# A change to a kernel

A Trainium2 kernel in raw Bass. Each change is traced through the code before it is run; then its result is given, and at the end why.

## The inputs

From the reference program:

~~~python
kernel_name = 'mk_gnn_preln_d4_gnn_r32_960b0e'
~~~

The reference program's inputs, by name, type and shape:

~~~text
x: float32 [3125, 64]
src: int32 [50000]
dst: int32 [50000]
edge_attr_32: float32 [50000, 32]
edge_type_16: int32 [50000]
edge_type_8: int32 [50000]
L0_gnn_weight: float32 [16, 64, 64]
L1_gnn_W_l: float32 [64, 64]
L1_gnn_b_l: float32 [64]
L1_gnn_W_r: float32 [64, 64]
L2_gnn_w1: float32 [160, 64]
L2_gnn_b1: float32 [64]
L2_gnn_w2: float32 [64, 64]
L2_gnn_b2: float32 [64]
L2_gnn_w3: float32 [128, 64]
L2_gnn_b3: float32 [64]
L2_gnn_w4: float32 [64, 64]
L2_gnn_b4: float32 [64]
L2_gnn_gamma: float32 [64]
L2_gnn_beta: float32 [64]
L3_gnn_rule_ids: int32 [4]
L3_gnn_W_r: float32 [8, 64, 64]
L3_gnn_Wq_w: float32 [64, 64]
L3_gnn_Wq_bias: float32 [64]
L3_gnn_Wk_w: float32 [192, 64]
L3_gnn_Wk_bias: float32 [64]
L3_gnn_rule_emb: float32 [32, 64]
L3_gnn_bias: float32 [64]
L3_gnn_ln_g: float32 [64]
L3_gnn_ln_b: float32 [64]
~~~

## The kernel

This version passes the check below. Parts that the changes do not touch are left out, as marked.

~~~python
import concourse.bass as bass
from concourse import mybir
from contextlib import ExitStack
P = 128
SG = 8
def network(nc, a, out, N, E):
    fp32, i32, bf16 = mybir.dt.float32, mybir.dt.int32, mybir.dt.bfloat16
    ALU, ACT = mybir.AluOpType, mybir.ActivationFunctionType
    AX = mybir.AxisListType.X
    PE_ = mybir.EngineType.PE
    SP_ = mybir.EngineType.SP
    DVE_, ACT_ = mybir.EngineType.DVE, mybir.EngineType.Activation
    D = a["x"].shape[1]
    ED = a["edge_attr_32"].shape[1]
    R0 = a["L0_gnn_weight"].shape[0]
    R3 = a["L3_gnn_W_r"].shape[0]
    NR = a["L3_gnn_rule_ids"].shape[0]
    TE = -(-E // P)
    TN = -(-N // P)
    SLOTS = -(-(TE + TN - 1) // (2 * SG)) * 2 * SG
    G = SLOTS // SG
    SC = -(-SLOTS // P)
    NT = TN + 1
    assert NT % 2 == 0 and SLOTS - (TE + TN - 1) <= 1 and G % 2 == 0
    M = NT // 2
    C = NT * D
# ... lines 27 to 30 left out
    with ctx:
# ... lines 32 to 41 left out
        table1_d = dram("table1", (NT * P, D))
        table2_d = dram("table2", (NT * P, D))
        table3_d = dram("table3", (NT * P, R3 * 2 * D))
# ... lines 45 to 47 left out
        W = D + 1
        PIECES = (16, 16, 12, 8)
        FIRST = [sum(PIECES[:c]) for c in range(len(PIECES))]
        START = [SG * f for f in FIRST]
        ROWS_OF = [SG * n for n in PIECES]
        flat = sb("flat", [P, SLOTS * D])
        values = flat[:, 0:2 * P * W].rearrange("p (s d) -> p s d", d=W)
        taken = [0]
        def early(rows_, shape, dt=fp32):
# ... lines 57 to 59 left out
            x = flat[0:rows_, taken[0]:taken[0] + n]
            taken[0] += n
            assert taken[0] <= SLOTS * (D - 3)
            if dt != fp32:
                x = x.bitcast(dt)
            if len(shape) == 1:
                return x
# ... lines 67 to 72 stand in the diff
        iota_slot = sb("iota_slot", [P, SC])
        iota_tile = sb("iota_tile", [P, SC])
        iota_p = sb("iota_p", [P, 1])
        iota_node = sb("iota_node", [P, NT])
        zeros = sb("zeros", [P, 512])
        fill_i = early(1, [2 * P], i32)
        zero_i = early(1, [P], i32)
# ... lines 80 to 90 left out
        wr3 = sb("wr3", [P, R3, D])
# ... lines 92 to 96 left out
        rule_ids = sb("rule_ids", [NR, 1], i32)
        rule_rows = sb("rule_rows", [NR, D])
        ruleT = sb("ruleT", [D, NR])
        key_rule = sb("key_rule", [P, NR])
        rel_sum = sb("rel_sum", [P, R3])
        rel_key = sb("rel_key", [P, R3, D])
# ... lines 103 to 117 left out
        tile_idx1 = early(P, [TE], i32)
        tile_idx3 = sb("tile_idx3", [P, TE], i32)
# ... lines 120 to 124 left out
        uvT = sb("uvT", [P, 3 * C])
# ... lines 126 to 139 left out
        TG = -(-TE // SG)
        TRING = PLACES // SG
# ... lines 142 to 145 left out
        oh = sb("oh", [P, 2, SG, P])
# ... lines 147 to 163 left out
        ps = ctx.enter_context(nc.psum_tensor("ps", [P, 4096], fp32))
        acc = ps[:, 0:2048]
# ... lines 166 to 179 left out
        assert TN % CH == 0 and src_oh_at + BINS * BIN <= taken[0] and (2 * PICK + PICK) * P <= M * P
        src_oh = flat[:, src_oh_at:src_oh_at + BINS * BIN].bitcast(bf16).rearrange("p (q t k) -> p q t k", q=BINS, t=CH)
# ... lines 182 to 187 left out
        drop = sb("drop", [1, 1])
        drop_b = sb("drop_b", [P, 1])
        rescale = sb("rescale", [P, NT])
# ... lines 191 to 197 stand in the diff
        wqk = early(P, [2 * NR])
        bqk = early(P, [NR])
        b23 = early(P, [D])
# ... lines 201 to 205 left out
        assert 8 < M <= 16 and M * P + 2 * NR * M <= 2048
        def pair(name):
            return paired[:, PAIRS.index(name), :]
# ... lines 209 to 211 left out
        assert all((SHIFT + PITCH * n) // 512 == (SHIFT + PITCH * n + W - 1) // 512 for n in range(NT)) and SHIFT + PITCH * NT <= 2048
        mixed = acc[:, SHIFT:SHIFT + PITCH * NT].rearrange("p (t d) -> p t d", d=PITCH)
        QR = D + NR
# ... lines 215 to 217 left out
        KEPT = (PIECES[LAST - 1] * SG) * W
        assert KEPT + WIDE - W + ROWS_OF[LAST] * WIDE <= 2 * P * W
        padded = flat[:, KEPT + WIDE - W:KEPT + WIDE - W + ROWS_OF[LAST] * WIDE]
# ... lines 221 to 223 left out
        assert ASIDE <= WIDE - W and all(room_of(n) // 512 == (room_of(n) + WIDE - 1) // 512 for n in range(NT))
# ... lines 225 to 231 left out
        S = {}
        def s(name):
            if name not in S:
                S[name] = sem(name)
            return S[name]
        for name in ("init", "const", "scratch", "x_in", "weights", "dst_in", "dve"):
            s(name)
        tile_gat = [s(f"tiles_gathered{b}") for b in range(TRING)]
# ... lines 240 to 244 left out
        assert G % RING == 0
# ... lines 246 to 252 left out
        def slot_places(engine, g):
            return loaded(engine, slot_row[0:1, g, 1, :], (PLACES - 1) * W)
        def slot_places3(engine, g):
            return loaded(engine, slot_row[0:1, g, 2, :], (PLACES - 1) * 2 * D)
        def tiles_in(k):
            return min(SG, TE - k * SG)
# ... lines 259 to 270 stand in the diff
            for g in range(G):
                step(g, g % RING, G - g)
        BIG, FAR = 1e38, 2.0 ** 20
        def chunk(eng, c, step):
            for lg in range(PIECES[c]):
                step(FIRST[c] + lg, lg, lg % RING, PIECES[c] - lg)
        def summed(c, lg, left):
# ... lines 278 to 281 left out
            if c == 2:
                once = PIECES[c] - RING
                return [FIRST[c - 1] + lg] if lg < once else [FIRST[c - 1] + once + 2 * (lg - once) + k for k in range(2)]
            return [FIRST[c - 1] + 2 * lg + k for k in range(2)] if 2 * lg < PIECES[c - 1] else []
        def half_of(c, lg, b, left, k):
            return b % 2 if c < 2 or (c == 2 and left > RING) else k
        assert PIECES == (16, 16, 12, 8) and sum(PIECES) == G and SC == 4 and RING == 4
# ... lines 289 to 293 left out
        for q in range(2):
            hf = slice(q * D, (q + 1) * D)
# ... lines 296 to 318 left out
        def _(sp):
# ... lines 320 to 327 left out
            for j, name in enumerate(("src", "edge_type_16", "edge_type_8")):
                sp.dma_start(tile_pack[:, j, 0:SC - 1, :], a[name][0:(SC - 1) * P * P].rearrange("(c p k) -> p c k", p=P, k=P)).then_inc(s("tiles_in"), 16)
                sp.dma_start(tile_pack[0:TE - 1 - (SC - 1) * P, j, SC - 1, :],
                             a[name][(SC - 1) * P * P:full].rearrange("(p k) -> p k", k=P)).then_inc(s("tiles_in"), 16)
                sp.dma_start(tile_pack[TE - 1 - (SC - 1) * P:TE - (SC - 1) * P, j, SC - 1, 0:ELAST], a[name][full:E].unsqueeze(0)).then_inc(s("tiles_in"), 16)
            dflat = dst_d.rearrange("t k -> (t k)")
            sp.dma_start(dflat[1:E + 1].rearrange("(p k) -> p k", k=E // 16), a["dst"].rearrange("(p k) -> p k", k=E // 16)).then_inc(s("scratch"), 16)
            for j, name in enumerate(("src", "dst", "edge_type_16", "edge_type_8")):
                sp.dma_start(pack_d[0:TE - 1, j * P:(j + 1) * P], a[name][0:full].rearrange("(t k) -> t k", k=P)).then_inc(s("scratch"), 16)
                sp.dma_start(pack_d[TE - 1:TE, j * P:j * P + ELAST], a[name][full:E].unsqueeze(0)).then_inc(s("scratch"), 16)
# ... lines 338 to 341 left out
            def table_out(l, n, b, table):
                sp.wait_ge(s("tabA"), NT * l + n + 1)
                sp.wait_ge(s("tabB"), NT * l + n + 1)
                sp.dma_start(table[bass.ds(n * P, P), :], stage[:, b, :]).then_inc(tab[b], 16)
# ... lines 346 to 353 left out
            sp.dma_start(ea_d[E:TE * P, :].rearrange("n d -> (n d)").unsqueeze(0), zeros[0:1, :].unsqueeze(1).broadcast_to([1, (TE * P - E) * ED // 512, 512])).then_inc(s("ea_scratch"), 16)
# ... lines 355 to 364 left out
            def plain_table(src_, table, signal, count):
                for k, (t0, t1) in enumerate(HALVES):
                    sp.wait_ge(s(signal), count + k)
                    sp.dma_start(table[t0 * P:t1 * P, :].rearrange("(t p) d -> p t d", p=P), part(src_, t0, t1)).then_inc(s("plain_table_out"), 16)
            def src_in(q, b):
                first = (q + 1) * 2 * SG + 2 * SG - PICK
                sp.dma_start(src_row[:, b], src_d[first:first + PICK, :].rearrange("t k -> (t k)").unsqueeze(0).broadcast_to([P, PICK * P])).then_inc(srcs[b], 16)
# ... lines 372 to 374 left out
            plain_table(h[:], table1_d, "h", 3)
# ... lines 376 to 378 left out
            plain_table(u, table2_d, "plain_table", 1)
# ... lines 380 to 382 left out
            def drow_in(k, g, b):
                sp.wait_ge(s("ohT"), k * G + g + 1)
                sp.dma_start(drow[:, b], drel_d[bass.ds(g * SG, SG), :].rearrange("t k -> (t k)").unsqueeze(0).broadcast_to([P, SG * P])
                             .rearrange("p (s k) -> p s k", s=SG)).then_inc(drows[b], 16)
            sp.wait_ge(s("ea_slot_out"), 16 * SC)
# ... lines 388 to 393 stand in the diff
            sp.wait_ge(s("x_done"), 1)
            sp.dma_start(out[0:HALVES[0][1] * P, :].rearrange("(t p) d -> p t d", p=P), part(xs, *HALVES[0])).then_inc(s("stored"), 16)
            sp.wait_ge(s("x_done"), 2)
# ... lines 397 to 400 left out
        def _(pool):
            nc.gpsimd.iota(iota_n[:], pattern=[[1, P]], base=0, channel_multiplier=0, allow_small_or_imprecise_dtypes=True).then_inc(s("const"), 1)
# ... lines 403 to 407 left out
            nc.gpsimd.memset(ident[:], 0.0).then_inc(s("ident0"), 1)
            pool.wait_ge(s("ident0"), 1)
            nc.gpsimd.affine_select(out=ident[:], in_=ident[:], compare_op=ALU.not_equal, fill=1.0, base=0,
# ... lines 411 to 413 left out
            pool.dma_start(dflat[0:1].unsqueeze(0), fill_i[0:1, 0:1]).then_inc(s("scratch_fill"), 16)
            pool.dma_start(dflat[E + 1:(TE + 1) * P].unsqueeze(0), fill_i[0:1, 0:(TE + 1) * P - E - 1]).then_inc(s("scratch_fill"), 16)
# ... lines 416 to 419 left out
            for c in range(SC):
                n = min(P, SLOTS - START[c])
                at_ = bass.IndirectOffsetOnAxis(ap=slot_ti[0:n, c:c + 1], axis=0)
# ... lines 423 to 433 stand in the diff
                if g >= TRING:
                    pool.wait_ge(s("used"), g - TRING + 3 + 3)
                gather_tiles(0, g, table0_d.rearrange("n (r d) -> (n r) d", d=D), lambda p: got0[:, p, 0:D], tile_idx0)
                if g in TAKE_EA:
# ... lines 438 to 441 left out
                    nc.gpsimd.indirect_dma_start(ea_rows[0:ROWS_OF[c], :], None, ea_d.rearrange("(t e) d -> t (e d)", e=P),
                                                 bass.IndirectOffsetOnAxis(ap=slot_ti[0:ROWS_OF[c], c:c + 1], axis=0)).then_inc(s("ea_taken"), 16)
            pool.wait_ge(s("weights"), NW)
            nc.gpsimd.indirect_dma_start(rule_rows[:], None, a["L3_gnn_rule_emb"][:, :],
                                         bass.IndirectOffsetOnAxis(ap=rule_ids[:, 0:1], axis=0)).then_inc(s("rule_rows"), 16)
            pool.wait_ge(s("plain_table_out"), 32)
            for g in range(TG):
                if g >= TRING:
                    pool.wait_ge(s("used"), G + g - TRING + 3 + 3)
                gather_tiles(1, g, table1_d[:, :], lambda p: got0[:, p, 0:D], tile_idx1)
            pool.wait_ge(s("plain_table_out"), 64)
            for g in range(TG):
# ... lines 454 to 462 stand in the diff
                    pool.wait_ge(s("qn"), 4)
                if k >= TRING:
                    pool.wait_ge(s("scored"), k - TRING + 3 + 3)
                    pool.wait_ge(s("values"), k - TRING + 3 + 1)
                gather_tiles(3, k, table3_d.rearrange("n (r d) -> (n r) d", d=2 * D), lambda p: got3[:, p, :], tile_idx3)
        @block.vector
        def _(dve):
            V = nc.vector
            chain = [0]
            def link(ins):
                chain[0] += 1
                ins.then_inc(s("dve"), 1)
                dve.wait_ge(s("dve"), chain[0])
# ... lines 476 to 482 left out
            def stage_free(eng, l, n):
                before = l * len(range(n % 4, NT, 4)) + n // 4
                if before:
                    eng.wait_ge(tab[n % 4], 16 * before)
            def table_half(n):
                dve.wait_ge(s("tab_ps"), 2 * n + 1)
                stage_free(dve, 0, n)
                V.tensor_copy(stage[:, n % 4, 0:512], acc[:, (n % 2) * 1024:(n % 2) * 1024 + 512]).then_inc(s("tabA"), 1)
            sums, squares = [0], [0]
            def centred(x, t0, t1):
                link(V.tensor_reduce(mean[:, t0:t1], part(x, t0, t1), AX, ALU.add))
                link(V.tensor_scalar(mean[:, t0:t1], mean[:, t0:t1], 1.0 / D, None, ALU.mult))
                V.tensor_tensor(part(v, t0, t1), part(x, t0, t1), mean[:, t0:t1].unsqueeze(2).broadcast_to([P, t1 - t0, D]), ALU.subtract).then_inc(s("centred"), 1)
            def deviation(between=None):
# ... lines 497 to 500 left out
                V.tensor_scalar(var[:], var[:], 1.0 / D, EPS, ALU.mult, ALU.add).then_inc(s("var"), 1)
# ... lines 502 to 508 left out
            def rectified():
                deviation()
                for t0, t1 in HALVES:
                    V.scalar_tensor_tensor(part(h, t0, t1), part(v, t0, t1), 0.0, each(std, t0, t1), ALU.max, ALU.mult).then_inc(s("h"), 1)
# ... lines 513 to 531 left out
            V.tensor_scalar(slot_n128[:], slot_n[:], float(P), None, ALU.mult).then_inc(s("slot_t"), 1)
# ... lines 533 to 537 left out
            dve.wait_ge(s("tiles_in"), 16 * 9)
# ... lines 539 to 568 left out
            def segment_bounds():
# ... lines 570 to 585 left out
                V.tensor_reduce(low_T[:], aux[0:2 * SC, 1024:1024 + P], AX, ALU.min).then_inc(s("bounds"), 1)
# ... lines 587 to 599 left out
            def onehots(g, b):
                for j in range(SG):
                    last = V.tensor_scalar(oh[:, b, j, :], iota_n[:], drel[:, bass.ds(g * SG + j, 1)], None, ALU.is_equal)
                last.then_inc(s("oh"), 1)
            def onehots_T(k, g, b):
                dve.wait_ge(drows[b], (k * G // 2 + 1) * 16 + (g - b) * 8)
                V.tensor_scalar(ohT[:, b], drow[:, b], iota_p[:, 0:1], None, ALU.is_equal).then_inc(s("ohT"), 1)
# ... lines 607 to 621 left out
            def picked(q, b):
                dve.wait_ge(s("src_used"), BINS + TN // CH * (q + 1))
                first = ((q + 1) * 2 * SG + 2 * SG - PICK) % PLACES
                V.tensor_reduce(got0[:, first:first + PICK, 0:D], picked_ps[b].rearrange("p k a d -> p k d a"), AX, ALU.add).then_inc(s("picked"), 1)
# ... lines 626 to 645 left out
            def blocks(name, ps_):
                for q in range(2):
                    hf = slice(q * D, (q + 1) * D)
# ... lines 649 to 654 left out
            V.tensor_reduce(rel_sum[:], wr3[:], AX, ALU.add).then_inc(s("rel_sum"), 1)
# ... lines 656 to 671 left out
            for q in range(2):
                hf = slice(q * D, (q + 1) * D)
# ... lines 674 to 681 left out
            for q in range(2):
                hf = slice(q * D, (q + 1) * D)
# ... lines 684 to 704 left out
            for t0, t1 in HALVES:
                V.tensor_tensor(part(u, t0, t1), part(tiles(acc), t0, t1), each(rcnt, t0, t1), ALU.mult).then_inc(s("u"), 1)
# ... lines 707 to 717 left out
            for k, (t0, t1) in enumerate(HALVES):
                dve.wait_ge(s("node_mm"), 5 + k)
                V.tensor_copy(part(u, t0, t1), part(tiles(acc), t0, t1)).then_inc(s("plain_table"), 1)
# ... lines 721 to 723 left out
            for k, (t0, t1) in enumerate(HALVES):
                dve.wait_ge(s("node_mm"), 9 + k)
                V.tensor_tensor(part(pre2, t0, t1), part(pre2, t0, t1), part(tiles(acc), t0, t1), ALU.add).then_inc(s("update_in"), 1)
# ... lines 727 to 735 left out
            def step2(g, b, left):
# ... lines 737 to 739 left out
                if g < TG:
                    tiles_landed(dve, 2, g)
                place = slot_places(DVE_, g)
                for j in range(SG):
                    last = V.tensor_tensor(msg[:, b % 2, j, :], eb[b % 2][:, j * D:(j + 1) * D], got[:, bass.ds(place[j], D)], ALU.add)
# ... lines 745 to 750 left out
            V.tensor_copy(part(u, t0, t1), part(tiles(acc), t0, t1)).then_inc(s("u"), 1)
            for k, (t0, t1) in enumerate(HALVES):
                dve.wait_ge(s("node_mm"), 13 + k)
                V.tensor_tensor(part(v, t0, t1), part(tiles(acc), t0, t1), part(pre2, t0, t1), ALU.add).then_inc(s("silu_in"), 1)
            for k, (t0, t1) in enumerate(HALVES):
                dve.wait_ge(s("node_mm"), 15 + k)
                V.tensor_tensor(part(v, t0, t1), part(tiles(acc), t0, t1), part(h, t0, t1), ALU.add).then_inc(s("centred"), 1)
            deviation(lambda: link(V.tensor_tensor(v, v, row("L2_gnn_gamma"), ALU.mult)))
            for t0, t1 in HALVES:
                link(V.tensor_tensor(part(v, t0, t1), part(v, t0, t1), each(std, t0, t1), ALU.mult))
# ... lines 761 to 766 stand in the diff
                V.tensor_tensor(stage[:, n % 4, :].rearrange("p (r q d) -> p r q d", q=2, d=D)[:, :, 1, :],
                                aux[:, n * D:(n + 1) * D].unsqueeze(1).broadcast_to([P, R3, D]), rel_key[:], ALU.add).then_inc(s("tabA"), 1)
            for k, (t0, t1) in enumerate(HALVES):
                dve.wait_ge(s("node_mm"), 19 + k)
# ... lines 771 to 783 stand in the diff
                V.tensor_copy(rule_e[:, lg * SG:(lg + 1) * SG, :].rearrange(both_halves, q=2), qr_ps[g % 2][:, :, :, D:QR])
                for j in range(SG):
                    last = V.tensor_tensor(msg[:, 0, j, :], qr_ps[g % 2][:, j // 4, j % 4, 0:D], flat[:, bass.ds(place[j] + (RING3 + D), D)], ALU.mult)
                last.then_inc(s("prod"), 1)
                dve.wait_ge(s("prod"), g + 3)
                V.tensor_reduce(base[:, g * SG:(g + 1) * SG], msg[:, 0], AX, ALU.add).then_inc(s("scored"), 1)
            def weights_of(w, b):
                dve.wait_ge(s("used"), 3 * G + w + 1)
                for j in range(SG):
                    last = V.tensor_scalar(oh[:, b % 2, j, :], iota_n[:], drel[:, bass.ds(w * SG + j, 1)], base[:, bass.ds(w * SG + j, 1)], ALU.is_equal, ALU.mult)
                last.then_inc(s("oh"), 1)
            def last_weights_of(k):
                w = FIRST[LAST] + k
                dve.wait_ge(s("used"), 3 * G + (w + 1 if k < 2 else FIRST[LAST] + 2 if k < 4 else w - 1))
                for j in range(SG):
                    last = V.tensor_scalar((oh, ohT)[k % 4 // 2][:, k % 2, j, :], iota_n[:], drel[:, bass.ds(w * SG + j, 1)], base[:, bass.ds(w * SG + j, 1)], ALU.is_equal, ALU.mult)
                last.then_inc(s("oh"), 1)
            def step3(c):
                def step(g, lg, b, left):
                    if left > 1:
                        before3(g + 1, (b + 1) % 2)
# ... lines 805 to 810 stand in the diff
                dve.wait_ge(s("sm_ps"), 4 * c + 1)
                link(V.tensor_tensor(top[0:n], room[0][0:n, 0:P], valid[0:n, c, :], ALU.min))
                link(V.tensor_tensor_scan(fore[0:n], seg_start[0:n, c, :], top[0:n], -BIG, ALU.add, ALU.max))
# ... lines 814 to 831 left out
                V.tensor_tensor(prob[:, 0:n, :], rule_e[:, 0:n, :], scores.unsqueeze(2).broadcast_to([P, n, NR]), ALU.add)
                link(V.tensor_tensor(prob_m[:, 0:n, :], rule_e[:, 0:n, :], room[0][:, 0:n].unsqueeze(2).broadcast_to([P, n, NR]), ALU.add))
# ... lines 834 to 836 left out
                link(V.tensor_reduce(scores, prob[:, 0:n, :], AX, ALU.add))
                if c == LAST:
                    last_weights_of(0)
                if c:
                    dve.wait_ge(s("drop_ps"), c)
                    link(V.tensor_copy(drop_b[:], room[1][:, 0:1]))
                    link(V.scalar_tensor_tensor(rescale[:], held[:, 0, c - 1, :], drop_b[:, 0:1], held[:, 1, c - 1, :], ALU.mult, ALU.add))
                    dve.wait_ge(s("used"), 2 + 3 * G + FIRST[c])
                    link(V.tensor_tensor(mixed[:, :, 0:W], mixed[:, :, 0:W], rescale[:].unsqueeze(2).broadcast_to([P, NT, W]), ALU.mult))
                else:
                    link(V.memset(values[:, :, D:W], 1.0))
                dve.sem_inc(s("mixed"), 1)
            dve.sem_inc(s("scored"), 2)
# ... lines 850 to 855 stand in the diff
                last_weights_of(k)
            dve.wait_ge(s("used"), 2 + 4 * G)
            link(V.tensor_scalar(den[:], mixed[:, :, D], 1e-30, None, ALU.max))
            link(V.reciprocal(den[:], den[:]))
            for t0, t1 in HALVES:
                link(V.tensor_tensor(part(v, t0, t1), mixed[:, t0:t1, 0:D], each(den, t0, t1), ALU.mult))
                V.tensor_tensor(part(v, t0, t1), part(v, t0, t1), row("L3_gnn_bias", t0, t1), ALU.add).then_inc(s("centred"), 1)
            deviation(lambda: link(V.tensor_tensor(v, v, row("L3_gnn_ln_g"), ALU.mult)))
            for t0, t1 in HALVES:
                link(V.tensor_tensor(part(v, t0, t1), part(v, t0, t1), each(std, t0, t1), ALU.mult))
# ... lines 866 to 868 left out
        def _(act):
            A = nc.scalar
            roots, moved, squares = [0], [0], [0]
            def root():
                for t0, t1 in HALVES:
                    squares[0] += 1
                    act.wait_ge(s("centred"), squares[0])
                    A.activation(part(u, t0, t1), part(v, t0, t1), ACT.Square).then_inc(s("squared"), 1)
                roots[0] += 1
                act.wait_ge(s("var"), roots[0])
                A.activation(std[:], var[:], ACT.Sqrt).then_inc(s("std"), 1)
            def take_transposed(dest):
                for m in range(0, M, 4):
                    n = min(4, M - m)
                    act.wait_ge(s("T_ps"), moved[0] + 1)
                    A.copy(dest[:, m:m + n, :], tp[moved[0] % 2][:, 0:n * P].rearrange("p (m k) -> p m k", m=n)).then_inc(s("T_sb"), 1)
# ... lines 885 to 891 left out
            for n in range(NT):
# ... lines 893 to 896 left out
                if n >= EARLY:
                    act.wait_ge(s("tab_ps"), 2 * n + 1)
                    A.copy(stage[:, n % 4, 0:512], acc[:, at_:at_ + 512]).then_inc(s("tabA"), 1)
                act.wait_ge(s("tab_ps"), 2 * n + 2)
                A.copy(stage[:, n % 4, 512:1024], acc[:, at_ + 512:at_ + 1024]).then_inc(s("tabB"), 1)
# ... lines 902 to 921 left out
            for k, (t0, t1) in enumerate(HALVES):
                act.wait_ge(s("elu_in"), 1 + k)
                A.activation(part(v, t0, t1), part(v, t0, t1), ACT.Exp).then_inc(s("elu_exp"), 1)
            root()
            take_transposed(hT)
            def take_ea(g, b):
                act.wait_ge(s("eaT_ps"), g + 3)
                act.wait_ge(s("eb_ps"), g + 1)
                A.copy(eaT[:, b % 2], tp[b % 2][:, 0:2 * P].rearrange("p (q k) -> p q k", q=2)).then_inc(s("eaT_sb"), 1)
            def step2(g, b, left):
# ... lines 932 to 934 left out
                A.activation(msg[:, b % 2], msg[:, b % 2], ACT.Silu).then_inc(s("silu"), 1)
# ... lines 936 to 940 left out
            A.copy(part(u, t0, t1), part(tiles(acc), t0, t1)).then_inc(s("u_second"), 1)
            take_transposed(uT)
            for k, (t0, t1) in enumerate(HALVES):
                act.wait_ge(s("silu_in"), 1 + k)
                A.activation(part(u, t0, t1), part(v, t0, t1), ACT.Silu).then_inc(s("silu_out"), 1)
# ... lines 946 to 948 left out
            take_transposed(hT)
            for n in range(NT):
                act.wait_ge(s("tab_ps"), 2 * NT + n + 1)
# ... lines 952 to 962 stand in the diff
                        to = padded_rows[:, lg * SG:(lg + 1) * SG, 0:D]
                    else:
                        to = values[:, START[c] % (2 * P) + lg * SG:START[c] % (2 * P) + (lg + 1) * SG, 0:D]
# ... lines 966 to 971 stand in the diff
                if c == LAST:
                    act.wait_ge(s("used"), 2 + 3 * G + FIRST[LAST - 1])
                    A.copy(flat[:, KEPT:KEPT + WIDE - W], zeros[:, 0:WIDE - W])
# ... lines 975 to 980 stand in the diff
                    A.activation(drop[:], drop[:], ACT.Exp, scale=float(D) ** -0.5).then_inc(s("drop"), 1)
                A.activation(prob[:, 0:n, :], prob[:, 0:n, :], ACT.Exp, scale=float(D) ** -0.5).then_inc(s("exp_out"), 1)
            root()
        @block.tensor
        def _(pe):
# ... lines 986 to 995 left out
            for c in range(SC):
                last = T.matmul(aux[:, 1024 + c * P:1024 + (c + 1) * P], reach[:, c:c + 1].broadcast_to([P, P]), ident[:], start=True, stop=True)
            last.then_inc(s("reach_row"), 1)
            def node_transposes(src, *ready):
                for m in range(0, M, 4):
# ... lines 1001 to 1004 left out
                    for j in range(m, min(M, m + 4)):
                        last = T.transpose(tp[moved[0] % 2][:, (j - m) * P:(j - m + 1) * P], part(src, 2 * j, 2 * j + 2).rearrange("p t d -> p (t d)"), ident[:])
# ... lines 1007 to 1018 left out
            def table_ps(l, n):
                hf = slice((n % 2) * D, (n % 2) * D + D)
                lhs = hT[hf, n // 2, :]
                if l == 0:
                    at_ = (n % 2) * 1024
                    for r, freed in enumerate(("tabA", "tabB")):
                        if n >= 2:
                            pe.wait_ge(s(freed), n - 1)
                        T.matmul(acc[:, at_ + 512 * r:at_ + 512 * r + 512], lhs, w0[hf].rearrange("p r d -> p (r d)")[:, 512 * r:512 * r + 512], start=True, stop=True).then_inc(s("tab_ps"), 1)
                else:
                    if n >= 4:
                        pe.wait_ge(s("tabB"), NT + n - 3)
                    T.matmul(acc[:, (n % 4) * 512:(n % 4) * 512 + 512], lhs, wr3[hf].rearrange("p r d -> p (r d)"), start=True, stop=True).then_inc(s("tab_ps"), 1)
            def clear_sums():
                for c in range(4):
                    T.matmul(acc[:, 512 * c:512 * c + 512], zeros[:, 0:P], zeros[:], start=True, stop=True, skip_group_check=True)
# ... lines 1035 to 1050 left out
            def gathered_sums(l):
                pitch, shift, width = ((PITCH, SHIFT, W), (D, 0, D))[l]
                def step(g, b, left):
# ... lines 1054 to 1056 left out
                    place = slot_places(PE_, g)
                    pe.wait_ge(s("oh"), l * G + g + 1)
# ... lines 1059 to 1103 left out
            T.transpose(aux[0:2 * SC, 1024:1024 + P], lows[:], ident[:]).then_inc(s("bounds_ps"), 1)
            pe.wait_ge(s("bounds"), 2)
            T.matmul(aux[:, 1536:1536 + 2 * SC], low_T[:].broadcast_to([2 * SC, P]), ident[0:2 * SC, 0:2 * SC], start=True, stop=True).then_inc(s("bounds_ps"), 1)
# ... lines 1107 to 1124 left out
            T.matmul(aux[:, 1664:1664 + NR], wk3[:].rearrange("p q d -> p (q d)"), ruleT[:], start=True, stop=True).then_inc(s("prep_ps"), 1)
            pe.wait_ge(s("prep"), 2)
            T.matmul(aux[:, 1024:1024 + NR], wqT, key_rule[:], start=True, stop=True)
            T.matmul(aux[:, 1024 + NR:1024 + 2 * NR], bq_col.broadcast_to([D, P]), key_rule[0:D, :], start=True, stop=True).then_inc(s("prep_ps"), 1)
# ... lines 1129 to 1137 left out
            pe.wait_ge(s("plain_table"), 2)
# ... lines 1139 to 1158 left out
            def step2(g, b, left):
# ... lines 1160 to 1168 left out
                pe.wait_ge(s("oh"), 2 * G + g + 1)
# ... lines 1170 to 1176 left out
            node_products(acc, uT, pair("w23"))
            node_transposes(u, *both("silu_out", 1))
            node_products(acc, uT, pair("w4"))
            node_transposes(h[:], *both("h", 7))
            pe.wait_ge(s("T_sb"), moved[0])
            node_products(aux, hT, pair("wk1"))
            for n in range(NT):
                table_ps(1, n)
            pe.wait_ge(s("tabA"), 2 * NT)
# ... lines 1186 to 1191 stand in the diff
                for j in range(SG):
                    last = T.matmul(qr_ps[g % 2][:, j // 4, j % 4], ohT[:, b % 2, j, :], qn_room[:, bass.ds(n[j] * QR, P)], start=True, stop=True)
                last.then_inc(s("qr_ps"), 1)
            def weigh(w, lw, b, n=None):
                n = n or slot_tiles(PE_, w)
                pe.wait_ge(s("oh"), 3 * G + w + 1)
                pe.wait_ge(s("values"), w + 1)
                for j in range(SG):
                    last = T.matmul(acc[:, bass.ds(n[j] * PITCH + SHIFT, W)], oh[:, b % 2, j, :], values[:, bass.ds(lw * SG + j, 1), :].rearrange("p s d -> p (s d)"),
                                    start=False, stop=True, skip_group_check=True)
                last.then_inc(s("used"), 1)
            def step3(c):
                def step(g, lg, b, left):
# ... lines 1205 to 1210 stand in the diff
            def mix(c):
                n = ROWS_OF[c]
                pe.wait_ge(s("scored"), 2 + FIRST[c] + PIECES[c])
                T.transpose(room[0][0:n, 0:P], base[:, START[c]:START[c] + n], ident[:]).then_inc(s("sm_ps"), 1)
                pe.wait_ge(s("sm"), 3 * c + 1)
                T.transpose(room[1][0:1, 0:n], fore[0:n, P - 1:P], ident[0:n, 0:n])
                T.transpose(room[2][0:1, 0:n], back[0:n, 0:1], ident[0:n, 0:n]).then_inc(s("sm_ps"), 1)
                pe.wait_ge(s("sm"), 3 * c + 2)
                T.matmul(room[3][0:n, 0:1], carry_f[0:1, 0:n], ident[0:1, 0:1], start=True, stop=True)
                T.matmul(room[3][0:n, 1:2], carry_b[0:1, 1:n + 1], ident[0:1, 0:1], start=True, stop=True).then_inc(s("sm_ps"), 1)
                pe.wait_ge(s("sm"), 3 * c + 3)
                T.transpose(room[0][:, 0:n], top[0:n, :], ident[0:n, 0:n]).then_inc(s("sm_ps"), 1)
                if c:
# ... lines 1224 to 1232 stand in the diff
                w = FIRST[LAST] + k
                from_left = loaded(PE_, slot_aside[0:1, 0, k, :], ASIDE)
                at_ = loaded(PE_, slot_aside[0:1, 1, k, :], room_of(NT - 1))
                pe.wait_ge(s("oh"), 3 * G + w + 1)
                pe.wait_ge(s("values"), w + 1)
                for j in range(SG):
                    last = T.matmul(acc[:, bass.ds(at_[j], WIDE)], (oh, ohT)[k % 4 // 2][:, k % 2, j, :],
                                    flat[:, bass.ds(from_left[j] + (KEPT + WIDE - W - ASIDE + (k * SG + j) * WIDE), WIDE)],
                                    start=False, stop=True, skip_group_check=True)
# ... lines 1242 to 1257 left out
~~~

## The check

Each version is built for the chip and then run in the instruction-level simulator with its race detector on. The run must end, and the outputs must be finite and agree with the reference within bounds. A version can fail by a data race, a semaphore race, a deadlock, NaN or inf, wrong values, a read of memory that it has not written, or a refusal by the build. The simulator fills memory that was never written with NaN and refuses most reads of bytes that still belong to an earlier tile.

## Change 1, to the kernel above

~~~diff
--- before.py
+++ after.py
@@ -67,6 +67,7 @@
             names = "abcd"[:len(shape)]
             return x.rearrange(f"p ({' '.join(names)}) -> p {' '.join(names)}", **dict(zip(names, shape)))
         PLACES = 64
+        WHOLE = (0, 16)
         got = early(P, [PLACES * W])
         ident = sb("ident", [P, P])
         iota_n = sb("iota_n", [P, P])
@@ -191,7 +192,24 @@
         den = sb("den", [P, NT])
         prob = uvT[:, 0:P * NR].rearrange("p (s r) -> p s r", r=NR)
         prob_m = uvT[:, P * NR:2 * P * NR].rearrange("p (s r) -> p s r", r=NR)
+        assert WHOLE[1] <= PIECES[0] and 2 * WHOLE[1] <= 2 * P // R3 and 2 * P * NR + 2 * WHOLE[1] * D <= 2 * C
+        ahead3 = uvT[:, 2 * P * NR:2 * P * NR + 2 * WHOLE[1] * D].rearrange("p (t d) -> p t d", d=D)
+        oh_room = oh.rearrange("p b j k -> p (b j k)")
+        typeT = oh_room[:, 0:2 * P].rearrange("p (c k) -> p c k", c=2)
+        sides3 = oh_room[:, 256:256 + 2 * R3 * D].rearrange("p (q r d) -> p q r d", q=2, d=D)
+        type3_room = oh_room[:, 1280:1280 + 2 * P]
+        type3 = type3_room[:, 0:2 * WHOLE[1] * R3].rearrange("p (t r) -> p t r", r=R3)
+        aheadT3 = oh_room[:, 1536:1536 + 2 * P].rearrange("p (b k) -> p b k", b=2)
+        type3_i = oh_room[:, 1792:1792 + 2 * WHOLE[1]].bitcast(i32).rearrange("p (k q) -> p k q", q=2)
+        sel = oh_room[:, 1824:1832]
+        of_eight = oh_room[:, 1840:1856]
+        rel_one = oh_room[:, 1856:1856 + D]
+        h_room = h.rearrange("p t d -> p (t d)")
+        rel_rows = h_room[:, 0:16 * D].rearrange("p (c d) -> p c d", d=D)
+        wk1_both = h_room[:, 16 * D:16 * D + P]
+        assert R3 * 16 == P
         RING3 = 2 * P * W
+        got3 = flat[:, RING3:RING3 + PLACES * 2 * D].rearrange("p (t d) -> p t d", d=2 * D)
         assert RING3 + PLACES * 2 * D <= SLOTS * (D - 3) and 2 * P * NR <= C
         PAIRS = ("wk1", "w1a", "w1b", "w3a", "wq", "wl", "wr", "w23", "w4", "centre")
         paired = early(P, [len(PAIRS), P])
@@ -259,12 +277,14 @@
         PICKS = 22
         def picks_of(k):
             return PICK if k % 2 and 1 <= k // 2 <= PICKS else 0
+        def ahead_of(l, k):
+            return 2 if l in (0, 3) and k < WHOLE[l // 3] else 0
+        def fetched(l, k):
+            return tiles_in(k) - ahead_of(l, k) - (picks_of(k) if l == 1 else 0)
         def tiles_landed(eng, l, k):
             b = k % TRING
-            def gathered_in(n, q):
-                return tiles_in(q) - (picks_of(q) if n == 1 else 0)
-            of_layers = sum(gathered_in(n, q) for n in range(l) for q in range(b, TG, TRING))
-            eng.wait_ge(tile_gat[b], 16 * (of_layers + sum(gathered_in(l, q) for q in range(b, k + 1, TRING))))
+            of_layers = sum(fetched(n, q) for n in range(l) for q in range(b, TG, TRING))
+            eng.wait_ge(tile_gat[b], 16 * (of_layers + sum(fetched(l, q) for q in range(b, k + 1, TRING))))
         EARLY = 6
         TAKE_EA = (12, 22, 32, 42)
         def groups(eng, step):
@@ -388,6 +408,7 @@
             for g in range(G):
                 drow_in(0, g, g % 2)
                 ea_in(g, g % 2)
+            plain_table(h[:], table1_d, "h", 7)
             tables_out(1, table3_d)
             for g in range(G):
                 drow_in(1, g, g % 2)
@@ -423,11 +444,16 @@
                 nc.gpsimd.indirect_dma_start(pack[0:n, c, :, :].rearrange("p a k -> p (a k)"), None, pack_d[:, :], at_).then_inc(s("packed"), 16)
                 nc.gpsimd.indirect_dma_start(dprev[0:n, c, :], None, dst_d[:, :], at_).then_inc(s("packed"), 16)
                 nc.gpsimd.indirect_dma_start(dnext[0:n, c, :], None, dst_d[:, :], at_, element_offset=2).then_inc(s("packed"), 16)
+            def gather_ahead(l, rows_):
+                for i in range(2 * WHOLE[l // 3]):
+                    t = i // 2 * SG + SG - 2 + i % 2
+                    nc.gpsimd.indirect_dma_start(rows_[:, i, :], None, table1_d[:, :],
+                                                 bass.IndirectOffsetOnAxis(ap=tile_idx1[:, t:t + 1], axis=0)).then_inc(s("ahead_in"), 16)
             pool.wait_ge(s("tables_made"), 1)
             for b in range(4):
                 pool.wait_ge(tab[b], 16 * len(range(b, NT, 4)))
             def gather_tiles(l, k, table, dest, idx):
-                for t in range(k * SG, k * SG + tiles_in(k) - (picks_of(k) if l == 1 else 0)):
+                for t in range(k * SG, k * SG + fetched(l, k)):
                     at_ = bass.IndirectOffsetOnAxis(ap=idx[:, t:t + 1], axis=0)
                     nc.gpsimd.indirect_dma_start(dest(t % PLACES), None, table, at_).then_inc(tile_gat[k % TRING], 16)
             for g in range(TG):
@@ -454,9 +480,10 @@
                 if g >= TRING:
                     pool.wait_ge(s("edge_sum"), g - TRING + 3 + 2)
                 gather_tiles(2, g, table2_d[:, :], lambda p: got0[:, p, 0:D], tile_idx1)
+            pool.wait_ge(s("plain_table_out"), 96)
+            gather_ahead(3, ahead3)
             for b in range(4):
                 pool.wait_ge(tab[b], 32 * len(range(b, NT, 4)))
-            got3 = flat[:, RING3:RING3 + PLACES * 2 * D].rearrange("p (t d) -> p t d", d=2 * D)
             for k in range(TG):
                 if k == 3:
                     pool.wait_ge(s("node_mm"), 20)
@@ -761,6 +788,15 @@
                 link(V.tensor_tensor(part(xs, t0, t1), part(xs, t0, t1), part(v, t0, t1), ALU.add))
                 centred(xs, t0, t1)
             rectified()
+            link(V.tensor_reduce(sel, ident.rearrange("p (i r) -> p r i", r=R3), AX, ALU.add))
+            link(V.tensor_reduce(of_eight, ident.rearrange("p (c r) -> p c r", r=R3), AX, ALU.add))
+            link(V.tensor_tensor(sides3[:, 0], rel_key[:], sel.unsqueeze(2).broadcast_to([P, R3, D]), ALU.mult))
+            link(V.tensor_reduce(rel_one, sides3[:, 0].rearrange("p r d -> p d r"), AX, ALU.add))
+            if 2 * WHOLE[1] * R3 < 2 * P:
+                link(V.memset(type3_room[:, 2 * WHOLE[1] * R3:], 0.0))
+            link(V.tensor_scalar(type3_i, tile_idx3[:, 0:SG * WHOLE[1]].rearrange("p (k j) -> p k j", j=SG)[:, :, SG - 2:SG], R3 - 1, None, ALU.bitwise_and))
+            V.tensor_tensor(type3, type3_i.rearrange("p k q -> p (k q)").unsqueeze(2).broadcast_to([P, 2 * WHOLE[1], R3]),
+                            iota_n[:, 0:R3].unsqueeze(1).broadcast_to([P, 2 * WHOLE[1], R3]), ALU.is_equal).then_inc(s("types"), 1)
             for n in range(NT):
                 dve.wait_ge(s("node_mm"), 17 + (n >= HALVES[1][0]))
                 stage_free(dve, 1, n)
@@ -771,13 +807,30 @@
                 V.tensor_tensor(qn[:, t0:t1, 0:D], part(tiles(aux), t0, t1), row("L3_gnn_Wq_bias", t0, t1), ALU.add).then_inc(s("qn"), 1)
             V.tensor_tensor(qn[:, :, D:QR], aux[:, M * P:M * P + NT * NR].rearrange("p (t r) -> p t r", r=NR),
                             bqk.unsqueeze(1).broadcast_to([P, NT, NR]), ALU.add).then_inc(s("qn"), 1)
+            dve.wait_ge(s("plain_table_out"), 96)
+            V.tensor_copy(wk1_both, pair("wk1")).then_inc(s("key_parts"), 1)
+            V.tensor_tensor(rel_rows, rel_one.unsqueeze(1).broadcast_to([P, 16, D]), of_eight.unsqueeze(2).broadcast_to([P, 16, D]), ALU.mult).then_inc(s("key_parts"), 1)
             def before3(g, b):
                 dve.wait_ge(s("qr_ps"), g + 1)
                 onehots_T(1, g, b)
+            def of_type3(k):
+                place = (k * SG + SG - 2) % PLACES
+                dve.wait_ge(s("ahead_done"), 0 + k)
+                dve.wait_ge(s("ahead_mm"), 0 + k + 1)
+                for q in range(2):
+                    V.tensor_tensor(sides3[:, q], acc[:, 512 * q:512 * q + 512].rearrange("p (r d) -> p r d", d=D),
+                                    type3[:, 2 * k + q].unsqueeze(2).broadcast_to([P, R3, D]), ALU.mult).then_inc(s("ahead_read"), 1)
+                dve.wait_ge(s("ahead_read"), 0 + 2 * k + 2)
+                if k >= TRING:
+                    dve.wait_ge(s("scored"), k - TRING + 3 + 3)
+                    dve.wait_ge(s("values"), k - TRING + 3 + 1)
+                V.tensor_reduce(got3[:, place:place + 2, 0:D], sides3.rearrange("p q r d -> p q d r"), AX, ALU.add).then_inc(s("ahead_done"), 1)
             def score(g, lg, b):
                 place = slot_places3(DVE_, g)
                 if g < TG:
                     tiles_landed(dve, 3, g)
+                if g < WHOLE[1]:
+                    dve.wait_ge(s("ahead_keys"), g + 1)
                 dve.wait_ge(s("scored"), g + 2)
                 dve.wait_ge(s("qr_ps"), g + 3)
                 both_halves = "p (q s) d -> p q s d"
@@ -805,6 +858,8 @@
                     for k, w in enumerate(summed(c, lg, left)):
                         weights_of(w, half_of(c, lg, b, left, k))
                     score(g, lg, b)
+                    if g + 1 < WHOLE[1]:
+                        of_type3(g + 1)
                 return step
             def mix(c):
                 n = ROWS_OF[c]
@@ -850,6 +905,8 @@
             dve.sem_inc(s("prod"), 2)
             for c in range(SC):
                 before3(FIRST[c], 0)
+                if c == 0:
+                    of_type3(0)
                 chunk(dve, c, step3(c))
                 mix(c)
             for k in range(1, PIECES[LAST]):
@@ -952,11 +1009,24 @@
                 stage_free(1, n)
                 A.copy(stage[:, n % 4, :].rearrange("p (r q d) -> p r q d", q=2, d=D)[:, :, 0, :],
                        acc[:, (n % 4) * 512:(n % 4) * 512 + 512].rearrange("p (r d) -> p r d", d=D)).then_inc(s("tabB"), 1)
+            def turned3(k):
+                act.wait_ge(s("ahead_T"), 0 + k + 1)
+                if k >= 2:
+                    act.wait_ge(s("ahead_mm"), 0 + k - 1)
+                A.copy(aheadT3[:, k % 2], acc[:, 1536:1536 + P]).then_inc(s("ahead_sb"), 1)
+            def keys3(k):
+                place = (k * SG + SG - 2) % PLACES
+                act.wait_ge(s("ahead_mm"), 0 + k + 1)
+                if k >= TRING:
+                    act.wait_ge(s("scored"), k - TRING + 3 + 3)
+                A.copy(got3[:, place:place + 2, D:2 * D], acc[:, 1024:1024 + 2 * D].rearrange("p (q d) -> p q d", q=2)).then_inc(s("ahead_keys"), 1)
             def step3(c):
                 def step(g, lg, b, left):
                     place = slot_places3(ACT_, g)
                     if g < TG:
                         tiles_landed(act, 3, g)
+                    if g < WHOLE[1]:
+                        act.wait_ge(s("ahead_done"), 0 + g + 1)
                     if c == 2:
                         act.wait_ge(s("used"), 3 * G + g - 2 * PIECES[0] + 3)
                     if c == LAST:
@@ -966,6 +1036,10 @@
                     for j in range(SG):
                         last = A.copy(to[:, j, :], flat[:, bass.ds(place[j] + RING3, D)])
                     last.then_inc(s("values"), 1)
+                    if g + 1 < WHOLE[1]:
+                        keys3(g + 1)
+                    if g + 2 < WHOLE[1]:
+                        turned3(g + 2)
                 return step
             for c in range(SC):
                 n = ROWS_OF[c]
@@ -975,6 +1049,12 @@
                     for lg in range(PIECES[LAST]):
                         A.copy(padded_rows[:, lg * SG:(lg + 1) * SG, W:WIDE], zeros[:, 0:SG * (WIDE - W)].rearrange("p (s d) -> p s d", s=SG))
                     A.activation(padded_rows[:, :, D:W], zeros[:, 0:ROWS_OF[LAST]].unsqueeze(2), ACT.Copy, bias=1.0).then_inc(s("padding"), 1)
+                if c == 0:
+                    act.wait_ge(s("typeT_ps"), 1)
+                    A.copy(typeT, acc[:, 1536:1536 + 2 * P].rearrange("p (c k) -> p c k", c=2)).then_inc(s("typeT_sb"), 1)
+                    turned3(0)
+                    keys3(0)
+                    turned3(1)
                 chunk(act, c, step3(c))
                 act.wait_ge(s("exp_in"), c + 1)
                 if c:
@@ -1186,6 +1266,24 @@
             node_products(aux, hT, pair("wq"), more=wqk)
             pe.wait_ge(s("tabB"), 2 * NT)
             pe.wait_ge(s("qn"), 4)
+            pe.wait_ge(s("types"), 1)
+            for c in range(2):
+                last = T.transpose(acc[:, 1536 + c * P:1536 + (c + 1) * P], type3_room[:, c * P:(c + 1) * P], ident[:])
+            last.then_inc(s("typeT_ps"), 1)
+            def turned3(k):
+                T.transpose(acc[:, 1536:1536 + P], ahead3[:, 2 * k:2 * k + 2, :].rearrange("p t d -> p (t d)"), ident[:]).then_inc(s("ahead_T"), 1)
+            def typed3(k):
+                pe.wait_ge(s("ahead_sb"), 0 + k + 1)
+                if k:
+                    pe.wait_ge(s("ahead_read"), 0 + 2 * k)
+                    pe.wait_ge(s("ahead_keys"), k)
+                for q in range(2):
+                    hf = slice(q * D, (q + 1) * D)
+                    T.matmul(acc[:, 512 * q:512 * q + 512], aheadT3[hf, k % 2, :], wr3[hf].rearrange("p r d -> p (r d)"), start=True, stop=True)
+                T.matmul(acc[:, 1024:1024 + P], aheadT3[:, k % 2, :], wk1_both, start=True, stop=False, skip_group_check=True)
+                last = T.matmul(acc[:, 1024:1024 + P], typeT[:, k // 8, :], rel_rows[:, 2 * (k % 8):2 * (k % 8) + 2, :].rearrange("p q d -> p (q d)"),
+                                start=False, stop=True, skip_group_check=True)
+                last.then_inc(s("ahead_mm"), 1)
             def query(g, b, n):
                 pe.wait_ge(s("ohT"), G + g + 3)
                 pe.wait_ge(s("prod"), g + 1)
@@ -1205,6 +1303,10 @@
                     n = slot_tiles(PE_, g)
                     earlier = [(w, slot_tiles(PE_, w)) for w in summed(c, lg, left)]
                     query(g, b, n)
+                    if g + 1 < WHOLE[1]:
+                        typed3(g + 1)
+                    if g + 2 < WHOLE[1]:
+                        turned3(g + 2)
                     for k, (w, n_w) in enumerate(earlier):
                         weigh(w, w if c < 3 else w - 2 * PIECES[0], half_of(c, lg, b, left, k), n_w)
                 return step
@@ -1224,9 +1326,18 @@
                     pe.wait_ge(s("drop"), c)
                     T.matmul(room[1][:, 0:1], drop[:].broadcast_to([1, P]), ident[0:1, 0:1], start=True, stop=True).then_inc(s("drop_ps"), 1)
                 pe.wait_ge(s("mixed"), c + 1)
-            clear_sums()
+            pe.wait_ge(s("typeT_sb"), 1)
+            pe.wait_ge(s("key_parts"), 2)
+            pe.wait_ge(s("ahead_in"), 16 * 32)
+            turned3(0)
+            typed3(0)
+            turned3(1)
             for c in range(SC):
                 chunk(pe, c, step3(c))
+                if c == 0:
+                    pe.wait_ge(s("ahead_read"), 32)
+                    pe.wait_ge(s("ahead_keys"), WHOLE[1])
+                    clear_sums()
                 mix(c)
             pe.wait_ge(s("padding"), 1)
             for k in range(PIECES[LAST]):
~~~

### Trace

1. The diff in order:
   - `WHOLE = (0, 16)`. `ahead3` goes into `uvT`. Eight views go into `oh`, and `rel_rows` and `wk1_both` go into `h`. `got3` is defined earlier.
   - `ahead_of`/`fetched` change the gather counts and the `tiles_landed` thresholds.
   - SP writes `h` to `table1_d` a second time.
   - Pool adds 32 gathers (`ahead_in`), which wait for `plain_table_out` 96.
   - DVE adds selectors and types, `key_parts`, `of_type3`, and a wait on `ahead_keys`.
   - ACT adds `turned3`, `keys3` and `typeT`.
   - PE adds transposes and matmuls in acc banks 0-3. `clear_sums()` moves behind chunk 0.

2. Sizes. The input shapes give R3=8 and D=64, so `stage` holds 1024 = R3*2*D, and the wr3 product is 512 wide. The new assert `R3 * 16 == P` holds. `oh` has 2*8*128 = 2048 columns: typeT 0-255, sides3 256-1279, type3_room 1280-1535, aheadT3 1536-1791, type3_i 1792-1823, sel 1824-1831, of_eight 1840-1855, rel_one 1856-1919. These are disjoint. The memset condition is 256 < 256, so the memset is skipped and type3 fills all 256 columns. `h` needs 1024+128 = 1152 columns. `assert 8 < M` gives NT>=18 and C>=1152, so it fits.

3. Do the gather counts agree? For l=3 and k<16, `fetched` is 6, and both Pool and the waiters use it. For l=0, `k < 0` is false, so the count is unchanged. `picks_of` still applies only to l=1. The counts agree.

4. Is the second table safe? `plain_table(h[:], table1_d, "h", 7)` waits for 7 and 8, the same counts that `node_transposes(h[:], *both("h", 7))` uses. `plain_table_out` goes 32, 64, 96. DVE waits for 96 before it writes `wk1_both` and `rel_rows` over `h`, and its earlier node_mm wait puts the PE transposes of `h` behind it. The old layer-1 gathers from table1_d were consumed long before h 7. Closed.

5. Is the arithmetic right? `sel[p,r]` is 1 where p%8=r, and `of_eight[p,c]` is 1 where p//8=c. `rel_one[p]` is rel_key of type p%8. Row (t%16)*8+r of `typeT` marks type r, and `rel_rows[:, 2*(k%8):+2]` picks exactly the two tiles of group k. For k=0: chunk 0, columns 0-1. For k=9: chunk 1, columns 2-3. For k=15: chunk 1, columns 14-15. The key is h*wk1 + rel_key, as in the table's q=1 half. The value is h*wr3 selected by type, the q=0 half. `tile_idx3 & 7` is the type, since table3 rows are (n r). The values are consistent.

6. PSUM, first trip. PE puts the typeT transposes into bank 3 after tabB 2*NT, so every ACT read of acc is over. `turned3(0)` waits for typeT_sb 1. `typed3(0)` waits for ahead_sb 1 and writes banks 0, 1 and 2. The K=64 halves of the wr3 product use rows 0-63 and 64-127 but go to different banks, so the row-tile rule of the Trainium skill (PSUM page, bank collisions) is kept. Bank 2 has start=True and then start=False over the same columns, so the second adds.

7. Middle trip, k=8. PE needs ahead_sb 9, ahead_read 16 and ahead_keys 8: both DVE reads and the ACT read of k=7 are done. `turned3(9)` then writes bank 3 after ahead_sb 9, which was ACT's read of k=8. ACT overwrites `aheadT3[:, 0]` for k=8 after ahead_mm 7, the end of typed3(6). Last trip: PE waits for ahead_read 32 and ahead_keys 16, and typed3(15) waited for ahead_sb 16, so `clear_sums()` meets no reader in any of the four banks.

8. Is anything added to acc before the clear? The body of `summed` for c=0 is left out. The weigh loop consumes earlier pieces, and chunk 0 has none. The printed c=2 and final returns use FIRST[c-1], which fits that reading.

9. Can a cycle form? In step g, PE runs query(g), typed3(g+1), turned3(g+2). typed3(g+1) needs of_type3(g), keys3(g) and ACT's turned3(g+1), all placed in step g-1 or the prologue. ACT step g needs ahead_done g+1, from DVE after score(g-1). DVE score(g) needs ahead_keys g+1, from ACT step g-1. Every dependency points backward. The prologue order on ACT (turned3(0), keys3(0), turned3(1)) matches PE's turned3(0), typed3(0), turned3(1). No cycle.

10. Ring reuse of got3. At k=8 of_type3 waits for scored 6 and values 4, the limits Pool uses for that group. keys3 waits for scored 6, and it touches only the key half, which DVE reads. Pool's k=16 rewrite of the same places waits for scored 14, and score(11) had waited for ahead_keys 12. values 12 likewise follows ahead_done 12. Slot groups past 15 are behind the g=15 waits. Closed.

11. RAW on DVE. sides3 is read after ahead_read 2k+2 and rewritten after ahead_done k. type3 was signalled by `types`, and DVE later waits for ahead_mm, which follows it through PE. The selectors are linked. The first oh write in chunk 1 follows ahead_mm 16, so typeT and aheadT3 are no longer read.

12. Are bytes in `flat` still live? ahead3 needs u and v free. Pool waits for plain_table_out 96, after both `h` halves consumed v, and after `deviation` used u. tile_idx1 lies in `flat`, and ACT's first value write follows ahead_in 512 through ahead_done, so the indices are still intact there.

13. A sharper question: `V.tensor_copy(wk1_both, pair("wk1"))` comes after qn 4, while Pool at k=3 waits only for node_mm 20 and qn 4, then writes flat from 16640+24*128 = 19712 upward. If `paired` lies there, nothing orders the copy. Value writes by ACT and key writes in the ring follow key_parts 2 through ahead_mm. The offset of `paired` depends on left-out `early` calls, so the printed lines do not show an overlap.

14. Legality. DVE reads one PSUM input per instruction, bitwise_and runs i32 to i32, and no Pool operand is in PSUM. The asserts on uvT depend on NR and NT, which the input shapes give as NR=4 and NT=26, so C=1664: 3072 <= 2*C = 3328 and 1024 <= C both hold.

15. Forecast: the handshakes close on every trip, with the `paired` placement of step 13 as the remaining risk of a race. The riskiest new access with a printed guard is the late clear over banks 0-3, closed by `pe.wait_ge(s("ahead_read"), 32)` and the ahead_keys wait. A pass is the likelier result.

Verdict before the run: it passes the check (chance of passing: 66 in 100).

### Result

The version failed with a data race.

~~~text
RaceCondition: Single-core race (core 0)
WRITE(flat) without proper synchronization with prior op READ(flat) which is DVE instruction #2325, but this WRITE is only synchronized with DVE instructions through #2324. The current op is SDMA packets on SWDGE queue 0 (qPoolDynamic) engines 0,1,2,3,4,5,6,7,8,9,10,11,12,13,14,15 (#1156 on engine 0).
Prior Instruction I-11410 : DVE TensorCopy wait:S[plain_table_out]>=96 out=[dt.float32@h_set+1024:[[1664, 128], [1, 128]]] in=[dt.float32@flat_set+19984:[[26624, 128], [1, 128]]]  update:S[key_parts]++1
Current Instruction I-4305 :  PL DMACopy out=[dt.float32@flat_set+19968:[[26624, 128], [1, 128]]] in=[dt.float32@table3_set:[[128, 26624], [1, 128]], dt.int32@tile_idx3_set+26:[[391, 128], [1, 1]], R[Pool_last_index_4303]] queue=qPoolDynamic mode=Copy oob_is_err=True cce_op=AluOpType.bypass single_packet=False ant_dge_precooked=False  update:S[tiles_gathered3]+=16
~~~

## Trying a fix

Step 13 found this order. The message puts `paired`'s first entry, `pair("wk1")`, at `flat` 19984, and Pool's tile 26 (k=3) at 16640 + 26*128 = 19968. Pool must wait for `key_parts` 1, the copy's increment, before writing.

~~~diff
--- before.py
+++ after.py
@@ -489,4 +489,5 @@
                     pool.wait_ge(s("node_mm"), 20)
                     pool.wait_ge(s("qn"), 4)
+                    pool.wait_ge(s("key_parts"), 1)
                 if k >= TRING:
                     pool.wait_ge(s("scored"), k - TRING + 3 + 3)
~~~

The copy of `wk1` raises `key_parts` to 1, so every ring write from k=3 on follows its read. The second increment comes later on the same engine and cannot satisfy the wait early. DVE reaches the copy without needing any gather of group 3, so no cycle forms; `plain_table_out` 96 already precedes this Pool code. What remains is a second fault hidden behind this one, such as an overlap through a left-out placement of an early tile. Chance of passing: 77 in 100.

The patched version passed the check.

The pass confirms that ordering Pool's k=3 gathers behind the copy removes the reported race, and no second fault showed in the simulator; the patched version was not run on a chip. This cures the fault. It gives up the overlap of the copy with the gathers from group 3 on. Moving the `plain_table_out` wait and the copy ahead of the fourth `qn` increment would let the old wait cover it, untested.

## Why change 1 failed

A gather may write shared bytes whose last reader is a compute instruction only after a completion that follows that reader. Before the change, `node_mm` 20 and `qn` 4 were enough for `paired`, as the passing kernel shows; the added copy comes after both.

A chip is exposed too: the Trainium skill's overview says engines run in parallel and synchronize only through semaphores. If the gather lands first, `wk1_both` takes gathered rows and the keys are wrong. Not run.

The trace in hindsight. Step 13 found the exact pair and the missing order, but left the overlap open: "the printed lines do not show an overlap". Step 15 then gave the unresolved race less weight than a pass.

The printed guard was evidence. Pool waits for `node_mm` 20 and `qn` 4 only at `k == 3`. Those are completions of late users of setup data, and `pair("wk1")`, `wqk` and `bqk` are `early` tensors in `flat`. Tiles 0 to 23 end at 19712, so the guard suggests that such data lies beyond. A new reader of `paired` placed after `qn` 4 escapes it. The exact offset could come only from the message.

Step 12 was also too narrow. It tested `tile_idx1` against ACT's value writes and left out Pool's ring gathers into `flat`, which are issued after the ahead gathers. No run reported a fault there, and the patched version leaves that part as it is.

To carry over. When a change adds a later read of a buffer that shares storage with a gather ring, check that the waits before the gather cover the new last reader. A wait placed at one particular group suggests where the shared bytes begin.
